# A change to a kernel

A Trainium2 kernel in raw Bass. Each change is traced through the code before it is run; then its result is given, and at the end why.

## The inputs

From the reference program:

~~~python
kernel_name = 'mk_decoder_postln_d1_seqx_r4_ef8fb2'
~~~

The reference program's inputs, by name, type and shape:

~~~text
x: float32 [16, 256, 256]
ctx_1024: float32 [16, 77, 256]
L0_attn_in_w: float32 [512, 256]
L0_attn_in_b: float32 [512]
L0_attn_conv_w: float32 [512, 1, 4]
L0_attn_conv_b: float32 [512]
L0_attn_xp_w: float32 [32, 512]
L0_attn_xp_b: float32 [32]
L0_attn_out_w: float32 [256, 16]
L0_attn_out_b: float32 [256]
L0_xattn_gamma_media: float32 [256]
L0_xattn_beta_media: float32 [256]
L0_xattn_gamma_lat: float32 [256]
L0_xattn_beta_lat: float32 [256]
L0_xattn_Wq: float32 [256, 1024]
L0_xattn_bq: float32 [1024]
L0_xattn_Wkv: float32 [256, 2048]
L0_xattn_bkv: float32 [2048]
L0_xattn_Wo: float32 [1024, 256]
L0_xattn_bo: float32 [256]
L0_ffn_expert_embeddings: float32 [8, 256]
L0_ffn_first_linear: float32 [8, 512, 256]
L0_ffn_second_linear: float32 [8, 256, 512]
~~~

## The kernel

This version passes the check below. Parts that the changes do not touch are left out, as marked.

~~~python
from contextlib import ExitStack
import numpy as np
import concourse.bass as bass
from concourse import mybir
F32 = mybir.dt.float32
F32R = mybir.dt.float32r
U32 = mybir.dt.uint32
ALU = mybir.AluOpType
ACT = mybir.ActivationFunctionType
AX = mybir.AxisListType
P = 128
B, S, D = 16, 256, 256
CTX = 77
H, DH = 8, 128
INNER = H * DH
DI, NST, TAPS = 512, 16, 4
E, I = 8, 512
NTOK = B * S
CAP = NTOK // E
EPS = 1e-5
KD = D // P
NT = S // P
NC = DI // P
KEYS = S + CTX
KCOL = KEYS + KEYS % 2
KT = 3
KROWS = [P, P, CTX]
ROW = D + 4
ST = CAP // P
QSCALE = float(DH) ** -0.5
S0, T0, AVB, WOB, G0 = 0, 2, 4, 5, 6
V_INB, V_CW, V_CB, V_BQ, V_BK, V_BV = 0, 4, 20, 24, 32, 40
V_GM, V_BM, V_GL, V_BL, V_N = 48, 50, 52, 54, 56
UNITS = [
    [("k", 1, "att"), ("v", 1, "att"), ("v", 2, "att")],
    [("k", 2, "att"), ("q", 1, "att"), ("in", 0, "nxt")],
    [("k", 3, "att"), ("in", 1, "nxt"), ("v", 3, "att")],
    [("k", 4, "att"), ("q", 2, "att"), ("v", 4, "att"), ("ctxT", 0, "nxt")],
    [("k", 5, "att"), ("xp", 0, "nxt"), ("v", 5, "att"), ("x2T", 0, "prv")],
    [("k", 6, "att"), ("q", 3, "att"), ("op", 0, "nxt"), ("dots", 0, "prv")],
    [("k", 7, "att"), ("ln", 0, "nxt"), ("ln", 1, "nxt")],
    [("cum", 0, "prv"), ("k", 0, "nxt"), ("q", 0, "nxt"), ("v", 0, "nxt")],
]
FLAT = [u for slot in UNITS for u in slot]
assert len(FLAT) % 2 == 0
def need(eng, sem, value):
    if isinstance(value, int) and value <= 0:
        return
    eng.wait_ge(sem, value)
def at(b, value):
    return isinstance(b, int) and b == value
def build(nc, x, xT, ctxt, in_w, xp_w, out_w, vecs, vec16, Wq, Wkv, Wo, bo, emb, W1, W2, out):
    slots = nc.dram_tensor("slots", (E * CAP + 4 * P, ROW), F32).ap()
    accd = nc.dram_tensor("accd", (NTOK + CAP, D), F32).ap()
    top = ExitStack()
    with top:
        def sb(name, shape, dt=F32, where=top):
            return where.enter_context(nc.sbuf_tensor(name, shape, dt))
        def sem(name):
            return top.enter_context(nc.semaphore(name))
        ps = top.enter_context(nc.psum_tensor("ps", [P, 8, 512], F32))
        ident = sb("ident", [P, P])
        powm = sb("powm", [P, 4])
        one = ExitStack()
        def s1(name, shape, dt=F32):
            return sb(name, shape, dt, one)
# ... lines 67 to 73 left out
        vec = s1("vec", [P, V_N])
# ... lines 75 to 84 left out
        kv_hi = [s1(f"kv_hi{i}", [P, KD, KCOL], F32R) for i in range(2)]
# ... lines 86 to 95 left out
        oT_hi = s1("oT_hi", [P, 2, S], F32R)
        oT_lo = s1("oT_lo", [P, 2, S], F32R)
# ... lines 98 to 103 left out
        hp = s1("hp", [P, NC, S + TAPS - 1])
        cv = s1("cv", [P, NC, S])
        th = s1("th", [P, NC, S])
# ... lines 107 to 114 left out
        lnp = s1("lnp", [P, NT, D])
        x1 = [s1(f"x1_{i}", [P, NT, D]) for i in range(2)]
# ... lines 117 to 126 left out
        full = s1("full", [P, KD, KCOL])
        xb = s1("xb", [P, NT, D])
        c_st = s1("c_st", [P, NT, 6])
        c_mv = s1("c_mv", [P, NT, 2])
        c_vv = s1("c_vv", [P, NT])
        c_rs = s1("c_rs", [P, NT])
        xrow = s1("xrow", [P, NT, ROW])
        x2T = s1("x2T", [P, KD, S])
# ... lines 135 to 153 left out
        def s2(name, shape, dt=F32):
            return sb(name, shape, dt, two)
# ... lines 156 to 172 left out
        LR = 4
        LC = NTOK // (P * LR)
# ... lines 175 to 187 left out
        bvb_set, cvec_mm, cvec_set = sem("bvb_set"), sem("cvec_mm"), sem("cvec_set")
# ... lines 189 to 191 left out
        t_mm, pTh_set, pTl_set, av_mm, oTh_set, oTl_set, wo_mm = (
            sem("t_mm"), sem("pTh_set"), sem("pTl_set"), sem("av_mm"), sem("oTh_set"), sem("oTl_set"), sem("wo_mm"))
        k_mm, kh_set, kl_set = sem("k_mm"), sem("kh_set"), sem("kl_set")
        q_mm, qh_set, ql_set = sem("q_mm"), sem("qh_set"), sem("ql_set")
        v_mm, vh_set, vl_set = sem("v_mm"), sem("vh_set"), sem("vl_set")
        in_mm, hp_set, tap_set, cv_set, th_set, h2_set = (
            sem("in_mm"), sem("hp_set"), sem("tap_set"), sem("cv_set"), sem("th_set"), sem("h2_set"))
        xp_mm, e1_set, ut_set, th2_set, dec_set, gt_set, inp_set, ys_set = (
            sem("xp_mm"), sem("e1_set"), sem("ut_set"), sem("th2_set"), sem("dec_set"), sem("gt_set"),
            sem("inp_set"), sem("ys_set"))
        op_mm, xa_set, ast_set, amv_set, avv_set, ars_set = (
            sem("op_mm"), sem("xa_set"), sem("ast_set"), sem("amv_set"), sem("avv_set"), sem("ars_set"))
        lnp_set, x1p_set, x1_set, ln_mm, lnf_set = (
            sem("lnp_set"), sem("x1p_set"), sem("x1_set"), sem("ln_mm"), sem("lnf_set"))
        xst_set, xmv_set, xvv_set, xrs_set, cxn_set, ctx_mm, cxf_set = (
            sem("xst_set"), sem("xmv_set"), sem("xvv_set"), sem("xrs_set"), sem("cxn_set"), sem("ctx_mm"), sem("cxf_set"))
        kvh_set, kvl_set = sem("kvh_set"), sem("kvl_set")
        xb_set, cst_set, cmv_set, cvv_set, crs_set, x2_set, x2_st = (
            sem("xb_set"), sem("cst_set"), sem("cmv_set"), sem("cvv_set"), sem("crs_set"), sem("x2_set"), sem("x2_st"))
        x2T_mm, x2T_set, dots_mm, m8_set, i8_set, idx_set, mask_set, dd_set, w2u_set, den_set, w1_set = (
            sem("x2T_mm"), sem("x2T_set"), sem("dots_mm"), sem("m8_set"), sem("i8_set"), sem("idx_set"),
            sem("mask_set"), sem("dd_set"), sem("w2u_set"), sem("den_set"), sem("w1_set"))
        route_step, tot_set, cum_mm, seen_set, prod_set, rank_set, slot_set, sc_done = (
            sem("route_step"), sem("tot_set"), sem("cum_mm"), sem("seen_set"), sem("prod_set"), sem("rank_set"),
            sem("slot_set"), sem("sc_done"))
# ... lines 217 to 225 left out
        def need_apart(eng, sem, value):
            need(eng, sem, value)
            if not isinstance(value, int):
                eng.sem_inc(passed, 1)
        def freed(name, idx, b):
            return {
                "k": (kl_set, 8 * b + idx + 1), "q": (ql_set, 4 * b + idx + 1), "v": (vl_set, 6 * b + idx + 1),
                "in": (hp_set, 2 * b + idx + 1), "ctxT": (cxf_set, b + 1), "xp": (inp_set, b + 1),
                "op": (xa_set, b + 1), "ln": (lnf_set, 2 * b + idx + 1), "x2T": (x2T_set, b + 1),
                "dots": (i8_set, 2 * b + 2), "cum": (prod_set, b + 1),
            }[name]
        def batch_of(who, b):
            return {"att": b, "nxt": b + 1, "prv": b - 1}[who]
        def units(slot, have):
            at = sum(len(u) for u in UNITS[:slot])
            return [(*u, at + n) for n, u in enumerate(UNITS[slot]) if u[2] in have]
        def before(place, b, have, had):
            for n in range(place - 2, -1, -2):
                if FLAT[n][2] in have:
                    return freed(FLAT[n][0], FLAT[n][1], batch_of(FLAT[n][2], b))
            for n in range(len(FLAT) - 2 + place % 2, -1, -2):
                if FLAT[n][2] in had:
                    return freed(FLAT[n][0], FLAT[n][1], batch_of(FLAT[n][2], b - 1))
            return None
        def bank(place):
            return ps[:, G0 + place % 2, :]
        def bodies(eng, body):
            nxt, prv, att = {"nxt"}, {"prv"}, {"att"}
            body(-1, 1, nxt, set())
            body(0, 0, att | nxt, nxt)
            with eng.Fori(0, (B - 2) // 2) as i:
                for u in range(2):
                    body(2 * i + 1 + u, (1 + u) % 2, att | nxt | prv, att | nxt if u == 0 else att | nxt | prv)
            body(B - 1, (B - 1) % 2, att | prv, att | nxt | prv)
            body(B, B % 2, prv, att | prv)
        def ap(t):
            return t.bitcast(F32)
# ... lines 263 to 268 left out
        CHUNKS = [(wo_v[:, 4 * c:4 * c + 4, :], 3, c) for c in range(2)]
# ... lines 270 to 272 left out
        def wpart(w, which, k, lo_col, n):
            return w[:, which, 1024 * k + lo_col:1024 * k + lo_col + n]
# ... lines 275 to 298 left out
            def body(b, par, have, had):
                if "nxt" in have and not at(b, -1):
                    a = b + 1
                    need(sp, in_mm, 2 * a)
                    sp.dma_start(xts[:], xT_d[bass.ds(a, 1)].rearrange("o p k s -> (o p) k s")).then_inc(xT_ld, 16)
                    need(sp, cxn_set, a)
                    sp.dma_start(cxs[:], ctxt[bass.ds(a, 1)].rearrange("o p d -> (o p) d")).then_inc(ctx_ld, 16)
                    need(sp, xa_set, a)
                    sp.dma_start(xs[:], x_d[bass.ds(a, 1)].rearrange("o p t d -> (o p) t d")).then_inc(x_ld, 16)
                if "prv" in have:
                    c = b - 1
                    need(sp, x2_set, 2 * c + 2)
                    sp.dma_start(acc_rows[bass.ds(c, 1)].rearrange("o p t d -> (o p) t d"),
                                 xrow[:, :, 0:D]).then_inc(x2_st, 16)
# ... lines 313 to 343 left out
        def _(pe):
            def three(dst, hi1, lo1, hi2, lo2, first, last):
                pe.matmul(dst, hi1, lo2, start=first, stop=False, skip_group_check=True)
                pe.matmul(dst, lo1, hi2, start=False, stop=False, skip_group_check=True)
                return pe.matmul(dst, hi1, hi2, start=False, stop=last, skip_group_check=True)
            def scores(b, h):
                n = 8 * b + h
                need(pe, kl_set, n + 1)
                if h % 2 == 0:
                    need(pe, ql_set, 4 * b + h // 2 + 1)
                need(pe, exp_set, 2 * n)
                for t in range(NT):
                    c = (h % 2) * S + t * P
                    last = three(ps[:, S0 + t, 0:KCOL], q_hi[:, h // 2 % 2, c:c + P], q_lo[:, h // 2 % 2, c:c + P],
                                 k_hi[:, h % 2, :], k_lo[:, h % 2, :], True, True)
                last.then_inc(s_mm, 1)
            def turn(m, ring):
                need(pe, norm_set, 2 * m + 2)
                for j in range(KT):
                    if j == 0:
                        need(pe, pTl_set, 2 * m - 1)
                    if j == 2:
                        need(pe, pTl_set, 2 * m)
                    for t in range(NT):
                        r = KROWS[j]
                        last = pe.transpose(ps[0:r, T0 + j // 2, (j % 2) * S + t * P:(j % 2) * S + t * P + P],
                                            prob[:, ring, t, j * P:j * P + r], ident[:])
                    if j:
                        last.then_inc(t_mm, 1)
            def weighted(m, h, vdone):
                need(pe, pTl_set, 2 * m + 2)
                need(pe, vl_set, vdone)
                need(pe, oTl_set, m)
                for j in range(KT):
                    r, c = KROWS[j], slice(h * DH, (h + 1) * DH)
                    last = three(ps[:, AVB, 0:S], v_hi[0:r, j, c], v_lo[0:r, j, c], pT_hi[0:r, j, :], pT_lo[0:r, j, :],
                                 j == 0, j == KT - 1)
                last.then_inc(av_mm, 1)
            def project(m, h):
                need(pe, oTl_set, m + 1)
                for t in range(NT):
                    c = slice(t * P, (t + 1) * P)
                    last = three(ps[:, WOB, t * D:(t + 1) * D], oT_hi[:, h % 2, c], oT_lo[:, h % 2, c],
                                 w_hi[:, 3, h * D:(h + 1) * D], w_lo[:, 3, h * D:(h + 1) * D],
                                 h == 0 and t == 0, h == H - 1)
                last.then_inc(wo_mm, 1)
            def unit(name, idx, bb, par, g):
# ... lines 391 to 421 left out
                if name == "xp":
                    need(pe, h2_set, 2 * bb + 2)
                    for ct in range(NC):
                        last = pe.matmul(g[0:80, 0:S], xpw[:, ct, :], th[:, ct, :], start=ct == 0, stop=ct == NC - 1)
                    last.then_inc(xp_mm, 1)
                if name == "op":
                    need(pe, ys_set, bb + 1)
# ... lines 429 to 435 left out
                    last.then_inc(ctx_mm, 1)
                if name == "ln":
                    need(pe, lnp_set, 2 * bb + 2)
                    for t in range(NT):
                        last = pe.transpose(g[:, t * P:(t + 1) * P], lnp[:, t, idx * P:(idx + 1) * P], ident[:])
                    last.then_inc(ln_mm, 1)
                if name == "x2T":
                    need(pe, x2_set, 2 * bb + 2)
# ... lines 444 to 470 left out
            def body(b, par, have, had):
                for h in range(H):
                    m = 8 * b + h - 1
                    here = "att" in have
                    prev = here if h else "prv" in have
                    prev2 = here if h > 1 else "prv" in have
                    if here:
                        scores(b, h)
                    if prev:
                        turn(m, (h - 1) % 2)
                    for name, idx, who, place in units(h, have):
                        if free := before(place, b, have, had):
                            need(pe, *free)
                        if at(b, -1) and name == "k":
                            pe.wait_ge(w_lo_set, len(CHUNKS))
                        unit(name, idx, batch_of(who, b), par if who == "att" else 1 - par, bank(place))
                    if at(b, -1) and h == 1:
                        pe.wait_ge(w_lo_set, 2)
                        pe.wait_ge(bvb_set, 1)
                        bvb = cv[:].rearrange("p c s -> p (c s)")
                        for g in range(H):
                            for part in (w_lo, w_hi):
                                pe.matmul(ps[:, AVB, 0:D], bvb[:, g * P:(g + 1) * P],
                                          ap(part[:, 3, g * D:(g + 1) * D]), start=g == 0 and part is w_lo, stop=False)
                        pe.matmul(ps[:, AVB, 0:D], ones[0:1, :], bor[:], start=False, stop=True).then_inc(cvec_mm, 1)
                    if prev:
                        hh = (h - 1) % H
                        bb = b if h else b - 1
                        if at(b, 0) and h == 1:
                            pe.wait_ge(cvec_set, 1)
                        weighted(m, hh, 6 * bb + (3 if hh < 4 else 6))
                    if prev2:
                        if h == 2:
                            need(pe, xb_set, b)
                        project(m - 1, (h - 2) % H)
            bodies(pe, body)
            def rows(e, u, loaded):
                need(pe, xsl_ld[u], loaded)
                need(pe, xtl_set, 2 * e)
                for k in range(KD):
                    for s in range(ST):
                        last = pe.transpose(ps[:, k, s * P:(s + 1) * P], xsl[u][:, s, k * P:(k + 1) * P], ident[:])
                    last.then_inc(xt_mm, 1)
            def inner(e, u):
                need(pe, xtl_set, 2 * e + 2)
                need(pe, wl_set, 2 * e + 2)
                for i in range(I // P):
                    need(pe, hl_set, 4 * e - 3 + i)
                    for k in range(KD):
                        c = slice(k * I + i * P, k * I + (i + 1) * P)
                        last = three(ps[:, 2 + i, :], w1_hi[u][:, c], w1_lo[u][:, c], xs_hi[:, k, :], xs_lo[:, k, :],
                                     k == 0, k == KD - 1)
                    last.then_inc(h_mm, 1)
            def outer(e, u):
                need(pe, hl_set, 4 * e + 4)
                for s in range(ST):
                    if s % 2 == 0:
                        need(pe, yo_set, 4 * e - 2 + s)
                    for i in range(I // P):
                        c = slice(i * D, (i + 1) * D)
                        last = three(ps[:, 6 + s // 2, (s % 2) * D:(s % 2 + 1) * D], h_hi[:, i, s * P:(s + 1) * P],
                                     h_lo[:, i, s * P:(s + 1) * P], w2_hi[u][:, c], w2_lo[u][:, c],
                                     i == 0, i == I // P - 1)
                    if s % 2:
                        last.then_inc(o_mm, 1)
# ... lines 536 to 549 left out
        def _(act):
            IDN = ACT.Identity
            def unit(name, idx, bb, par, g):
                if name == "k":
                    n = 8 * bb + idx
                    need(act, k_mm, n + 1)
                    need(act, s_mm, n - 1)
                    act.activation(k_hi[:, idx % 2, :], g[:, 0:KCOL], IDN,
                                   bias=vec[:, V_BK + idx:V_BK + idx + 1]).then_inc(kh_set, 1)
                if name == "q":
                    n = 4 * bb + idx
                    need(act, q_mm, n + 1)
                    need(act, s_mm, 2 * n - 2)
                    for c in range(2):
                        h = 2 * idx + c
                        last = act.activation(q_hi[:, idx % 2, c * S:(c + 1) * S], g[:, c * S:(c + 1) * S], IDN,
                                              bias=vec[:, V_BQ + h:V_BQ + h + 1])
                    last.then_inc(qh_set, 1)
                if name == "v":
                    j, half = idx % KT, idx // KT
                    need(act, v_mm, 6 * bb + idx + 1)
                    need(act, av_mm, 8 * bb - 4 + 4 * half)
                    act.activation(v_hi[0:KROWS[j], j, half * 512:(half + 1) * 512], g[0:KROWS[j], :],
                                   ACT.Copy).then_inc(vh_set, 1)
                if name == "in":
                    need(act, in_mm, 2 * bb + idx + 1)
                    need(act, cv_set, 2 * bb - 1 + idx)
                    for c in range(2):
                        ct = 2 * idx + c
                        last = act.activation(hp[:, ct, TAPS - 1:], g[:, c * S:(c + 1) * S], IDN,
                                              bias=vec[:, V_INB + ct:V_INB + ct + 1])
                    last.then_inc(hp_set, 1)
                if name == "xp":
                    need(act, xp_mm, bb + 1)
                    act.activation(e1[:], g[0:NST, 0:S], ACT.Exp, bias=v16[:, 0:1], scale=0.5).then_inc(e1_set, 1)
                    need(act, ut_set, bb + 1)
                    act.activation(th2[:], ut[:], ACT.Tanh, scale=0.5).then_inc(th2_set, 1)
                    need(act, e1_set, bb + 1)
                    need(act, ys_set, bb)
                    act.activation(dec[:], e1[:], ACT.Exp, scale=-1.0).then_inc(dec_set, 1)
                if name == "ctxT":
                    need(act, ctx_mm, bb + 1)
                    need(act, kvl_set, 3 * bb - 2)
                    for k in range(KD):
                        last = act.activation(full[:, k, S:KEYS], g[:, k * 80:k * 80 + CTX], IDN,
                                              bias=vec[:, V_BM + k:V_BM + k + 1], scale=vec[:, V_GM + k:V_GM + k + 1])
                    last.then_inc(cxf_set, 1)
                if name == "ln":
                    need(act, ln_mm, 2 * bb + idx + 1)
                    need(act, kvl_set, 3 * bb - 1 + idx)
                    act.activation(full[:, idx, 0:S], g[:, 0:S], IDN, bias=vec[:, V_BL + idx:V_BL + idx + 1],
                                   scale=vec[:, V_GL + idx:V_GL + idx + 1]).then_inc(lnf_set, 1)
                if name == "x2T":
                    need(act, x2T_mm, bb + 1)
                    need(act, dots_mm, bb)
                    act.activation(x2T[:].rearrange("p k s -> p (k s)"), g, ACT.Copy).then_inc(x2T_set, 1)
                if name == "dots":
                    need(act, dd_set, bb + 1)
                    need(act, slot_set, bb)
                    act.activation(w2u[:], dd[:], ACT.Exp).then_inc(w2u_set, 1)
# ... lines 610 to 612 left out
            def body(b, par, have, had):
                for h in range(H):
                    n = 8 * b + h
                    here = "att" in have
                    prev = here if h else "prv" in have
                    if prev:
                        need(act, av_mm, n - 1)
                        need(act, t_mm, 2 * n - 1)
                        act.activation(pT_hi[:, 0:2, :].rearrange("p j s -> p (j s)"), ps[:, T0, :],
                                       ACT.Copy).then_inc(pTh_set, 1)
                        need(act, t_mm, 2 * n)
                        act.activation(pT_hi[0:CTX, 2, :], ps[0:CTX, T0 + 1, 0:S], ACT.Copy).then_inc(pTh_set, 1)
                    if here:
                        need(act, nmx_set, n + 1)
                        need(act, t_mm, 2 * n - 2)
                        for t in range(NT):
                            act.activation(prob[:, h % 2, t, 0:KEYS], ps[:, S0 + t, 0:KEYS], ACT.Exp,
                                           bias=nmx[:, h % 2, t:t + 1], scale=QSCALE,
                                           accum_out=rsum[:, h % 2, t:t + 1]).then_inc(exp_set, 1)
                    if at(b, -1):
                        _, which, half = CHUNKS[h]
                        need(act, raw_ld[h % 2], 16 * (h // 2 + 1))
                        act.activation(w_hi[:, which, 1024 * half:1024 * (half + 1)], raw[:, h % 2, :],
                                       ACT.Copy).then_inc(w_hi_set, 1)
                    for name, idx, who, place in units(h, have):
                        unit(name, idx, batch_of(who, b), par if who == "att" else 1 - par, bank(place))
                    if prev:
                        need(act, av_mm, n)
                        need(act, wo_mm, n - 2)
                        act.activation(oT_hi[:, (h - 1) % 2, :], ps[:, AVB, 0:S], ACT.Copy).then_inc(oTh_set, 1)
                    if h in (2, 3) and "nxt" in have:
                        a, u = b + 1, h - 2
                        need(act, cv_set, 2 * a + u + 1)
                        need(act, xp_mm, a)
                        act.activation(th[:, 2 * u:2 * u + 2, :], cv[:, 2 * u:2 * u + 2, :], ACT.Tanh,
                                       scale=0.5).then_inc(th_set, 1)
            bodies(act, body)
            def parts(e, u):
                need(act, w1r_ld, 16 * e + 16)
                need(act, h_mm, 4 * e - 4)
                act.activation(w1_hi[u][:], w1r[:], ACT.Copy).then_inc(wh_set, 1)
                need(act, w2r_ld, 16 * e + 16)
                need(act, o_mm, 2 * e - 2)
                act.activation(w2_hi[u][:], w2r[:], ACT.Copy).then_inc(wh_set, 1)
            def xparts(e):
                for k in range(KD):
                    need(act, xt_mm, 2 * e + k + 1)
                    need(act, h_mm, 4 * e)
                    act.activation(xs_hi[:, k, :], ps[:, k, :], ACT.Copy).then_inc(xth_set, 1)
            def relu(e):
                for i in range(I // P):
                    need(act, h_mm, 4 * e + i + 1)
                    need(act, o_mm, 2 * e)
                    act.activation(h_hi[:, i, :], ps[:, 2 + i, :], ACT.Relu).then_inc(hh_set, 1)
            def result(e, u):
                need(act, wsl_set, e + 1)
                need(act, add_done, 64 * (e - 1))
                for s in range(ST):
                    if s % 2 == 0:
                        need(act, o_mm, 2 * e + s // 2 + 1)
                    act.activation(yo[u][:, s, :], ps[:, 6 + s // 2, (s % 2) * D:(s % 2 + 1) * D], ACT.Copy,
                                   scale=wsl[u][:, s:s + 1]).then_inc(yo_set, 1)
# ... lines 675 to 702 left out
        def _(dve):
            def minus(dst, src, hi):
                return dve.tensor_tensor(dst, src, ap(hi), ALU.subtract)
            def unit(name, idx, bb, par, g):
# ... lines 707 to 755 left out
                if name == "dots":
# ... lines 757 to 760 left out
                    for t in range(NT):
                        need_apart(dve, m8_set, 2 * bb + t + 1)
                        dve.max_index(i8[:, t, :], m8[:, t, :], g[:, t * E:(t + 1) * E]).then_inc(i8_set, 1)
                    dve.tensor_tensor(dd[:], m8[:, :, 1], m8[:, :, 0], ALU.subtract).then_inc(dd_set, 1)
                    need(dve, i8_set, 2 * bb + 2)
                    dve.tensor_copy(idxf[:], i8[:, :, 0:2]).then_inc(idx_set, 1)
# ... lines 767 to 770 left out
                if name == "cum":
                    need(dve, cum_mm, bb + 1)
                    cum = g[:, 0:NT * E].rearrange("p (t e) -> p t e", e=E)
                    dve.tensor_tensor(prod[:].rearrange("p (t c) e -> p t c e", c=2),
                                      cum.unsqueeze(2).broadcast_to([P, NT, 2, E]), mask[:],
                                      ALU.mult).then_inc(prod_set, 1)
                    need(dve, prod_set, bb + 1)
                    dve.tensor_reduce(rank[:].rearrange("p t c -> p (t c)"), prod[:], AX.X,
                                      ALU.add).then_inc(rank_set, 1)
            def conv(a, u):
                need(dve, hp_set, 2 * a + u + 1)
                for k in range(TAPS):
                    for c in range(2):
                        ct = 2 * u + c
                        w = vec[:, V_CW + 4 * ct + k:V_CW + 4 * ct + k + 1]
                        src = hp[:, ct, k:k + S]
                        if k == 0:
                            op = dve.tensor_scalar(cv[:, ct, :], src, w, vec[:, V_CB + ct:V_CB + ct + 1],
                                                   ALU.mult, ALU.add)
                        else:
                            need(dve, tap_set, 12 * a + 6 * u + 2 * (k - 1) + c + 1)
                            op = dve.scalar_tensor_tensor(out=cv[:, ct, :], in0=src, scalar=w, in1=cv[:, ct, :],
                                                          op0=ALU.mult, op1=ALU.add)
                        if k < TAPS - 1:
                            op.then_inc(tap_set, 1)
                op.then_inc(cv_set, 1)
            def silu(a, u):
                need(dve, th_set, 2 * a + u + 1)
                o = (slice(None), slice(2 * u, 2 * u + 2), slice(None))
                dve.scalar_tensor_tensor(out=th[o], in0=th[o], scalar=1.0, in1=cv[o], op0=ALU.add,
                                         op1=ALU.mult).then_inc(h2_set, 1)
            dve.wait_ge(vec_ld, 16)
            dve.wait_ge(xpr_ld, 16)
# ... lines 804 to 816 left out
            def body(b, par, have, had):
                for h in range(H):
# ... lines 819 to 821 left out
                    if here:
                        need(dve, s_mm, n + 1)
                        dve.tensor_reduce(mx[:, h % 2, :], ps[:, S0:S0 + NT, 0:KEYS], AX.X, ALU.max).then_inc(mx_set, 1)
                        need(dve, mx_set, n + 1)
                        dve.tensor_scalar(nmx[:, h % 2, :], mx[:, h % 2, :], -QSCALE, None,
                                          ALU.mult).then_inc(nmx_set, 1)
                    if prev:
                        need(dve, pTh_set, 2 * n - 1)
                        minus(pT_lo[:, 0:2, :].rearrange("p j s -> p (j s)"), ps[:, T0, :],
                              pT_hi[:, 0:2, :].rearrange("p j s -> p (j s)")).then_inc(pTl_set, 1)
                        need(dve, pTh_set, 2 * n)
                        minus(pT_lo[0:CTX, 2, :], ps[0:CTX, T0 + 1, 0:S], pT_hi[0:CTX, 2, :]).then_inc(pTl_set, 1)
                    if at(b, -1):
                        _, which, half = CHUNKS[h]
                        o = (slice(None), which, slice(1024 * half, 1024 * (half + 1)))
                        need(dve, w_hi_set, h + 1)
                        minus(w_lo[o], raw[:, h % 2, :], w_hi[o]).then_inc(w_lo_set, 1)
                    if h in (3, 4) and "nxt" in have:
                        silu(b + 1, h - 3)
                    todo = units(h, have)
                    for name, idx, who, place in todo[:1]:
                        unit(name, idx, batch_of(who, b), par if who == "att" else 1 - par, bank(place))
                    if here:
                        need(dve, exp_set, 2 * n + 2)
                        dve.reciprocal(rinv[:, h % 2, :], rsum[:, h % 2, :]).then_inc(rinv_set, 1)
                    for name, idx, who, place in todo[1:]:
                        unit(name, idx, batch_of(who, b), par if who == "att" else 1 - par, bank(place))
                    if prev:
                        need(dve, oTh_set, n)
                        minus(oT_lo[:, (h - 1) % 2, :], ps[:, AVB, 0:S], oT_hi[:, (h - 1) % 2, :]).then_inc(oTl_set, 1)
                    if h == 2 and "prv" in have:
                        c = b - 1
                        need(dve, wo_mm, 8 * b)
                        need(dve, x1_set, b)
                        dve.tensor_tensor(xb[:].rearrange("p t d -> p (t d)"), ps[:, WOB, :],
                                          x1[1 - par][:].rearrange("p t d -> p (t d)"), ALU.add).then_inc(xb_set, 1)
                        need(dve, xb_set, b)
                        for t in range(NT):
                            dve.bn_stats(c_st[:, t, :], xb[:, t, :]).then_inc(cst_set, 1)
                        for t in range(NT):
                            need_apart(dve, cst_set, 2 * c + t + 1)
                            dve.bn_aggr(c_mv[:, t, :], c_st[:, t, :]).then_inc(cmv_set, 1)
                        need(dve, cmv_set, 2 * c + 2)
                        dve.tensor_scalar(c_vv[:], c_mv[:, :, 1], EPS, None, ALU.add).then_inc(cvv_set, 1)
                    if h == 3 and "prv" in have:
                        need(dve, crs_set, b)
                        need(dve, x2_st, 16 * (b - 1))
                        need(dve, sc_done, 64 * (b - 1))
                        for t in range(NT):
                            dve.tensor_scalar(xrow[:, t, 0:D], xb[:, t, :], c_mv[:, t, 0:1], c_rs[:, t:t + 1],
                                              ALU.subtract, ALU.mult).then_inc(x2_set, 1)
                    if h in (2, 3) and "nxt" in have:
                        conv(b + 1, h - 2)
                    if h == 2 and "nxt" in have:
                        a = b + 1
                        need(dve, ctx_ld, 16 * a + 16)
# ... lines 878 to 883 left out
                        need(dve, ctx_mm, a)
                        dve.tensor_scalar(cxn[:], cxs[:], x_mv[:, 0:1], x_rs[:], ALU.subtract,
                                          ALU.mult).then_inc(cxn_set, 1)
                    if h == 4 and "nxt" in have:
                        a = b + 1
                        need(dve, cxf_set, a + 1)
                        need(dve, k_mm, 8 * (a - 1))
                        dve.tensor_copy(kv_hi[1 - par][:, :, S:KEYS], full[:, :, S:KEYS]).then_inc(kvh_set, 1)
                    if h == 5 and "nxt" in have:
                        a = b + 1
                        need(dve, ars_set, a + 1)
                        need(dve, ln_mm, 2 * a)
                        for t in range(NT):
                            dve.tensor_scalar(lnp[:, t, :], xa[:, t, :], a_mv[:, t, 0:1], a_rs[:, 1, t:t + 1],
                                              ALU.subtract, ALU.mult).then_inc(lnp_set, 1)
                        for t in range(NT):
                            dve.tensor_scalar(x1[1 - par][:, t, :], xa[:, t, :], a_mv[:, t, 0:1], a_rs[:, 0, t:t + 1],
                                              ALU.subtract, ALU.mult).then_inc(x1p_set, 1)
                    if h == 6 and "nxt" in have:
                        a = b + 1
                        for k in range(KD):
                            need(dve, lnf_set, 2 * a + k + 1)
                            dve.tensor_copy(kv_hi[1 - par][:, k, 0:S], full[:, k, 0:S]).then_inc(kvh_set, 1)
                    if h == 6 and "prv" in have:
                        need(dve, w2u_set, b)
                        dve.tensor_scalar(den[:], w2u[:], 1.0, None, ALU.add).then_inc(den_set, 1)
                        need(dve, den_set, b)
                        dve.reciprocal(wgt[:, :, 0], den[:]).then_inc(w1_set, 1)
                    if at(b, -1) and h == 0:
                        bvb = cv[:].rearrange("p c (g n) -> p (c g) n", n=P)
                        dve.tensor_copy(bvb, vec[:, V_BV:V_BV + H].unsqueeze(2).broadcast_to([P, H, P])
                                        ).then_inc(bvb_set, 1)
                    if at(b, -1) and h == 1:
                        dve.wait_ge(cvec_mm, 1)
                        dve.tensor_copy(cvec[:], ps[:, AVB, 0:D]).then_inc(cvec_set, 1)
            bodies(dve, body)
            def parts(e, u):
                need(dve, wh_set, 2 * e + 1)
                minus(w1_lo[u][:], w1r[:], w1_hi[u][:]).then_inc(wl_set, 1)
                need(dve, wh_set, 2 * e + 2)
                minus(w2_lo[u][:], w2r[:], w2_hi[u][:]).then_inc(wl_set, 1)
            def xparts(e):
                for k in range(KD):
                    need(dve, xth_set, 2 * e + k + 1)
                    minus(xs_lo[:, k, :], ps[:, k, :], xs_hi[:, k, :]).then_inc(xtl_set, 1)
            def relu(e):
                for i in range(I // P):
                    need(dve, hh_set, 4 * e + i + 1)
                    dve.scalar_tensor_tensor(out=h_lo[:, i, :], in0=ps[:, 2 + i, :], scalar=0.0, in1=ap(h_hi[:, i, :]),
                                             op0=ALU.max, op1=ALU.subtract).then_inc(hl_set, 1)
# ... lines 934 to 979 left out
        def _(pool):
# ... lines 981 to 997 left out
            STEPS = 12
# ... lines 999 to 1082 left out
            def add(e, u):
                need(pool, tku_set, e + 1)
                need(pool, add_done, 64 * e)
                for s in range(ST):
                    need_apart(pool, yo_set, 4 * e + s + 1)
                    pool.indirect_dma_start(accd, bass.IndirectOffsetOnAxis(tku[u][:, s:s + 1], 0), yo[u][:, s, :],
                                            None, compute_op=ALU.add).then_inc(add_done, 16)
# ... lines 1090 to 1097 left out
def kernel(**inputs):
# ... lines 1099 to 1101 left out
    def cols(v):
        return v.reshape(-1, P).T
    def blocks(m):
        return m.reshape(-1, P, m.shape[-1]).transpose(1, 0, 2)
# ... lines 1106 to 1131 left out
    for name, a in laid.items():
        a = np.ascontiguousarray(a)
        arrays[f"in_{name}"] = a
        args[name] = nc.dram_tensor(f"in_{name}", a.shape, mybir.dt.from_np(a.dtype), kind="ExternalInput").ap()
    out = nc.dram_tensor("out_0", (NTOK, D), F32, kind="ExternalOutput").ap()
# ... lines 1137 to 1140 left out
~~~

## The check

Each version is built for the chip and then run in the instruction-level simulator with its race detector on. The run must end, and the outputs must be finite and agree with the reference within bounds. A version can fail by a data race, a semaphore race, a deadlock, NaN or inf, wrong values, a read of memory that it has not written, or a refusal by the build. The simulator fills memory that was never written with NaN and refuses most reads of bytes that still belong to an earlier tile.

## Change 1, to the kernel above

~~~diff
--- before.py
+++ after.py
@@ -28,21 +28,21 @@
 ROW = D + 4
 ST = CAP // P
 QSCALE = float(DH) ** -0.5
-S0, T0, AVB, WOB, G0 = 0, 2, 4, 5, 6
+S0, T0, AVB, WOB, G0, NG = 0, 2, 3, 4, 5, 3
 V_INB, V_CW, V_CB, V_BQ, V_BK, V_BV = 0, 4, 20, 24, 32, 40
 V_GM, V_BM, V_GL, V_BL, V_N = 48, 50, 52, 54, 56
 UNITS = [
-    [("k", 1, "att"), ("v", 1, "att"), ("v", 2, "att")],
-    [("k", 2, "att"), ("q", 1, "att"), ("in", 0, "nxt")],
-    [("k", 3, "att"), ("in", 1, "nxt"), ("v", 3, "att")],
+    [("k", 1, "att"), ("v", 1, "att"), ("v", 2, "att"), ("in", 0, "nxt")],
+    [("k", 2, "att"), ("q", 1, "att"), ("in", 1, "nxt")],
+    [("k", 3, "att"), ("v", 3, "att")],
     [("k", 4, "att"), ("q", 2, "att"), ("v", 4, "att"), ("ctxT", 0, "nxt")],
-    [("k", 5, "att"), ("xp", 0, "nxt"), ("v", 5, "att"), ("x2T", 0, "prv")],
+    [("k", 5, "att"), ("v", 5, "att"), ("xp", 0, "nxt"), ("x2T", 0, "prv")],
     [("k", 6, "att"), ("q", 3, "att"), ("op", 0, "nxt"), ("dots", 0, "prv")],
-    [("k", 7, "att"), ("ln", 0, "nxt"), ("ln", 1, "nxt")],
+    [("k", 7, "att"), ("ln", 0, "nxt")],
     [("cum", 0, "prv"), ("k", 0, "nxt"), ("q", 0, "nxt"), ("v", 0, "nxt")],
 ]
 FLAT = [u for slot in UNITS for u in slot]
-assert len(FLAT) % 2 == 0
+assert len(FLAT) % NG == 0
 def need(eng, sem, value):
     if isinstance(value, int) and value <= 0:
         return
@@ -231,7 +231,7 @@
             return {
                 "k": (kl_set, 8 * b + idx + 1), "q": (ql_set, 4 * b + idx + 1), "v": (vl_set, 6 * b + idx + 1),
                 "in": (hp_set, 2 * b + idx + 1), "ctxT": (cxf_set, b + 1), "xp": (inp_set, b + 1),
-                "op": (xa_set, b + 1), "ln": (lnf_set, 2 * b + idx + 1), "x2T": (x2T_set, b + 1),
+                "op": (xa_set, b + 1), "ln": (lnf_set, 2 * b + 2), "x2T": (x2T_set, b + 1),
                 "dots": (i8_set, 2 * b + 2), "cum": (prod_set, b + 1),
             }[name]
         def batch_of(who, b):
@@ -240,15 +240,15 @@
             at = sum(len(u) for u in UNITS[:slot])
             return [(*u, at + n) for n, u in enumerate(UNITS[slot]) if u[2] in have]
         def before(place, b, have, had):
-            for n in range(place - 2, -1, -2):
+            for n in range(place - NG, -1, -NG):
                 if FLAT[n][2] in have:
                     return freed(FLAT[n][0], FLAT[n][1], batch_of(FLAT[n][2], b))
-            for n in range(len(FLAT) - 2 + place % 2, -1, -2):
+            for n in range(len(FLAT) - NG + place % NG, -1, -NG):
                 if FLAT[n][2] in had:
                     return freed(FLAT[n][0], FLAT[n][1], batch_of(FLAT[n][2], b - 1))
             return None
         def bank(place):
-            return ps[:, G0 + place % 2, :]
+            return ps[:, G0 + place % NG, :]
         def bodies(eng, body):
             nxt, prv, att = {"nxt"}, {"prv"}, {"att"}
             body(-1, 1, nxt, set())
@@ -364,6 +364,7 @@
                         need(pe, pTl_set, 2 * m - 1)
                     if j == 2:
                         need(pe, pTl_set, 2 * m)
+                        need(pe, oTl_set, m)
                     for t in range(NT):
                         r = KROWS[j]
                         last = pe.transpose(ps[0:r, T0 + j // 2, (j % 2) * S + t * P:(j % 2) * S + t * P + P],
@@ -436,8 +437,10 @@
                     last.then_inc(ctx_mm, 1)
                 if name == "ln":
                     need(pe, lnp_set, 2 * bb + 2)
-                    for t in range(NT):
-                        last = pe.transpose(g[:, t * P:(t + 1) * P], lnp[:, t, idx * P:(idx + 1) * P], ident[:])
+                    for k in range(KD):
+                        for t in range(NT):
+                            last = pe.transpose(g[:, k * S + t * P:k * S + (t + 1) * P],
+                                                lnp[:, t, k * P:(k + 1) * P], ident[:])
                     last.then_inc(ln_mm, 1)
                 if name == "x2T":
                     need(pe, x2_set, 2 * bb + 2)
@@ -476,6 +479,8 @@
                     prev2 = here if h > 1 else "prv" in have
                     if here:
                         scores(b, h)
+                    if at(b, 0) and h == 1:
+                        pe.wait_ge(cvec_set, 1)
                     if prev:
                         turn(m, (h - 1) % 2)
                     for name, idx, who, place in units(h, have):
@@ -496,8 +501,6 @@
                     if prev:
                         hh = (h - 1) % H
                         bb = b if h else b - 1
-                        if at(b, 0) and h == 1:
-                            pe.wait_ge(cvec_set, 1)
                         weighted(m, hh, 6 * bb + (3 if hh < 4 else 6))
                     if prev2:
                         if h == 2:
@@ -573,7 +576,7 @@
                                    ACT.Copy).then_inc(vh_set, 1)
                 if name == "in":
                     need(act, in_mm, 2 * bb + idx + 1)
-                    need(act, cv_set, 2 * bb - 1 + idx)
+                    need(act, cv_set, 4 * bb - 2 + 2 * idx)
                     for c in range(2):
                         ct = 2 * idx + c
                         last = act.activation(hp[:, ct, TAPS - 1:], g[:, c * S:(c + 1) * S], IDN,
@@ -595,10 +598,12 @@
                                               bias=vec[:, V_BM + k:V_BM + k + 1], scale=vec[:, V_GM + k:V_GM + k + 1])
                     last.then_inc(cxf_set, 1)
                 if name == "ln":
-                    need(act, ln_mm, 2 * bb + idx + 1)
-                    need(act, kvl_set, 3 * bb - 1 + idx)
-                    act.activation(full[:, idx, 0:S], g[:, 0:S], IDN, bias=vec[:, V_BL + idx:V_BL + idx + 1],
-                                   scale=vec[:, V_GL + idx:V_GL + idx + 1]).then_inc(lnf_set, 1)
+                    need(act, ln_mm, bb + 1)
+                    need(act, kvl_set, 3 * bb)
+                    for k in range(KD):
+                        act.activation(full[:, k, 0:S], g[:, k * S:(k + 1) * S], IDN,
+                                       bias=vec[:, V_BL + k:V_BL + k + 1],
+                                       scale=vec[:, V_GL + k:V_GL + k + 1]).then_inc(lnf_set, 1)
                 if name == "x2T":
                     need(act, x2T_mm, bb + 1)
                     need(act, dots_mm, bb)
@@ -615,6 +620,12 @@
                     n = 8 * b + h
                     here = "att" in have
                     prev = here if h else "prv" in have
+                    if h in (2, 4) and "nxt" in have:
+                        a, u = b + 1, h // 2 - 1
+                        need(act, cv_set, 4 * a + 2 * u + 2)
+                        need(act, xp_mm, a)
+                        act.activation(th[:, 2 * u:2 * u + 2, :], cv[:, 2 * u:2 * u + 2, :], ACT.Tanh,
+                                       scale=0.5).then_inc(th_set, 1)
                     if prev:
                         need(act, av_mm, n - 1)
                         need(act, t_mm, 2 * n - 1)
@@ -640,12 +651,6 @@
                         need(act, av_mm, n)
                         need(act, wo_mm, n - 2)
                         act.activation(oT_hi[:, (h - 1) % 2, :], ps[:, AVB, 0:S], ACT.Copy).then_inc(oTh_set, 1)
-                    if h in (2, 3) and "nxt" in have:
-                        a, u = b + 1, h - 2
-                        need(act, cv_set, 2 * a + u + 1)
-                        need(act, xp_mm, a)
-                        act.activation(th[:, 2 * u:2 * u + 2, :], cv[:, 2 * u:2 * u + 2, :], ACT.Tanh,
-                                       scale=0.5).then_inc(th_set, 1)
             bodies(act, body)
             def parts(e, u):
                 need(act, w1r_ld, 16 * e + 16)
@@ -777,23 +782,19 @@
                     need(dve, prod_set, bb + 1)
                     dve.tensor_reduce(rank[:].rearrange("p t c -> p (t c)"), prod[:], AX.X,
                                       ALU.add).then_inc(rank_set, 1)
-            def conv(a, u):
-                need(dve, hp_set, 2 * a + u + 1)
+            def conv(a, ct):
+                need(dve, hp_set, 2 * a + ct // 2 + 1)
                 for k in range(TAPS):
-                    for c in range(2):
-                        ct = 2 * u + c
-                        w = vec[:, V_CW + 4 * ct + k:V_CW + 4 * ct + k + 1]
-                        src = hp[:, ct, k:k + S]
-                        if k == 0:
-                            op = dve.tensor_scalar(cv[:, ct, :], src, w, vec[:, V_CB + ct:V_CB + ct + 1],
-                                                   ALU.mult, ALU.add)
-                        else:
-                            need(dve, tap_set, 12 * a + 6 * u + 2 * (k - 1) + c + 1)
-                            op = dve.scalar_tensor_tensor(out=cv[:, ct, :], in0=src, scalar=w, in1=cv[:, ct, :],
-                                                          op0=ALU.mult, op1=ALU.add)
-                        if k < TAPS - 1:
-                            op.then_inc(tap_set, 1)
-                op.then_inc(cv_set, 1)
+                    w = vec[:, V_CW + 4 * ct + k:V_CW + 4 * ct + k + 1]
+                    src = hp[:, ct, k:k + S]
+                    if k == 0:
+                        op = dve.tensor_scalar(cv[:, ct, :], src, w, vec[:, V_CB + ct:V_CB + ct + 1],
+                                               ALU.mult, ALU.add)
+                    else:
+                        need(dve, tap_set, 12 * a + 3 * ct + k)
+                        op = dve.scalar_tensor_tensor(out=cv[:, ct, :], in0=src, scalar=w, in1=cv[:, ct, :],
+                                                      op0=ALU.mult, op1=ALU.add)
+                    op.then_inc(tap_set if k < TAPS - 1 else cv_set, 1)
             def silu(a, u):
                 need(dve, th_set, 2 * a + u + 1)
                 o = (slice(None), slice(2 * u, 2 * u + 2), slice(None))
@@ -836,25 +837,36 @@
                         o = (slice(None), which, slice(1024 * half, 1024 * (half + 1)))
                         need(dve, w_hi_set, h + 1)
                         minus(w_lo[o], raw[:, h % 2, :], w_hi[o]).then_inc(w_lo_set, 1)
-                    if h in (3, 4) and "nxt" in have:
-                        silu(b + 1, h - 3)
+                    if h in (2, 4) and "nxt" in have:
+                        silu(b + 1, h // 2 - 1)
+                    if h == 1 and "nxt" in have:
+                        conv(b + 1, 0)
+                    if h == 2 and "prv" in have:
+                        c = b - 1
+                        need(dve, wo_mm, 8 * b)
+                        need(dve, x1_set, b)
+                        dve.tensor_tensor(xb[:].rearrange("p t d -> p (t d)"), ps[:, WOB, :],
+                                          x1[1 - par][:].rearrange("p t d -> p (t d)"), ALU.add).then_inc(xb_set, 1)
+                    if h == 3 and "prv" in have:
+                        need(dve, crs_set, b)
+                        need(dve, x2_st, 16 * (b - 1))
+                        need(dve, sc_done, 64 * (b - 1))
+                        for t in range(NT):
+                            dve.tensor_scalar(xrow[:, t, 0:D], xb[:, t, :], c_mv[:, t, 0:1], c_rs[:, t:t + 1],
+                                              ALU.subtract, ALU.mult).then_inc(x2_set, 1)
+                    if h == 4 and "nxt" in have:
+                        a = b + 1
+                        need(dve, cxf_set, a + 1)
+                        need(dve, k_mm, 8 * (a - 1))
+                        dve.tensor_copy(kv_hi[1 - par][:, :, S:KEYS], full[:, :, S:KEYS]).then_inc(kvh_set, 1)
                     todo = units(h, have)
                     for name, idx, who, place in todo[:1]:
                         unit(name, idx, batch_of(who, b), par if who == "att" else 1 - par, bank(place))
                     if here:
                         need(dve, exp_set, 2 * n + 2)
                         dve.reciprocal(rinv[:, h % 2, :], rsum[:, h % 2, :]).then_inc(rinv_set, 1)
-                    for name, idx, who, place in todo[1:]:
-                        unit(name, idx, batch_of(who, b), par if who == "att" else 1 - par, bank(place))
-                    if prev:
-                        need(dve, oTh_set, n)
-                        minus(oT_lo[:, (h - 1) % 2, :], ps[:, AVB, 0:S], oT_hi[:, (h - 1) % 2, :]).then_inc(oTl_set, 1)
                     if h == 2 and "prv" in have:
                         c = b - 1
-                        need(dve, wo_mm, 8 * b)
-                        need(dve, x1_set, b)
-                        dve.tensor_tensor(xb[:].rearrange("p t d -> p (t d)"), ps[:, WOB, :],
-                                          x1[1 - par][:].rearrange("p t d -> p (t d)"), ALU.add).then_inc(xb_set, 1)
                         need(dve, xb_set, b)
                         for t in range(NT):
                             dve.bn_stats(c_st[:, t, :], xb[:, t, :]).then_inc(cst_set, 1)
@@ -863,15 +875,13 @@
                             dve.bn_aggr(c_mv[:, t, :], c_st[:, t, :]).then_inc(cmv_set, 1)
                         need(dve, cmv_set, 2 * c + 2)
                         dve.tensor_scalar(c_vv[:], c_mv[:, :, 1], EPS, None, ALU.add).then_inc(cvv_set, 1)
-                    if h == 3 and "prv" in have:
-                        need(dve, crs_set, b)
-                        need(dve, x2_st, 16 * (b - 1))
-                        need(dve, sc_done, 64 * (b - 1))
-                        for t in range(NT):
-                            dve.tensor_scalar(xrow[:, t, 0:D], xb[:, t, :], c_mv[:, t, 0:1], c_rs[:, t:t + 1],
-                                              ALU.subtract, ALU.mult).then_inc(x2_set, 1)
-                    if h in (2, 3) and "nxt" in have:
-                        conv(b + 1, h - 2)
+                    for name, idx, who, place in todo[1:]:
+                        unit(name, idx, batch_of(who, b), par if who == "att" else 1 - par, bank(place))
+                    if prev:
+                        need(dve, oTh_set, n)
+                        minus(oT_lo[:, (h - 1) % 2, :], ps[:, AVB, 0:S], oT_hi[:, (h - 1) % 2, :]).then_inc(oTl_set, 1)
+                    if h in (1, 2, 3) and "nxt" in have:
+                        conv(b + 1, h)
                     if h == 2 and "nxt" in have:
                         a = b + 1
                         need(dve, ctx_ld, 16 * a + 16)
@@ -884,23 +894,18 @@
                         need(dve, ctx_mm, a)
                         dve.tensor_scalar(cxn[:], cxs[:], x_mv[:, 0:1], x_rs[:], ALU.subtract,
                                           ALU.mult).then_inc(cxn_set, 1)
-                    if h == 4 and "nxt" in have:
-                        a = b + 1
-                        need(dve, cxf_set, a + 1)
-                        need(dve, k_mm, 8 * (a - 1))
-                        dve.tensor_copy(kv_hi[1 - par][:, :, S:KEYS], full[:, :, S:KEYS]).then_inc(kvh_set, 1)
                     if h == 5 and "nxt" in have:
                         a = b + 1
                         need(dve, ars_set, a + 1)
-                        need(dve, ln_mm, 2 * a)
+                        need(dve, ln_mm, a)
                         for t in range(NT):
                             dve.tensor_scalar(lnp[:, t, :], xa[:, t, :], a_mv[:, t, 0:1], a_rs[:, 1, t:t + 1],
                                               ALU.subtract, ALU.mult).then_inc(lnp_set, 1)
+                    if h == 6 and "nxt" in have:
+                        a = b + 1
                         for t in range(NT):
                             dve.tensor_scalar(x1[1 - par][:, t, :], xa[:, t, :], a_mv[:, t, 0:1], a_rs[:, 0, t:t + 1],
                                               ALU.subtract, ALU.mult).then_inc(x1p_set, 1)
-                    if h == 6 and "nxt" in have:
-                        a = b + 1
                         for k in range(KD):
                             need(dve, lnf_set, 2 * a + k + 1)
                             dve.tensor_copy(kv_hi[1 - par][:, k, 0:S], full[:, k, 0:S]).then_inc(kvh_set, 1)
~~~

### Trace

1. Hunks in order.
- Bank constants: T0=2, AVB=3, WOB=4, G0=5, NG=3. `UNITS` is reordered ("in" 0 to slot 0, "in" 1 to slot 1, one "ln").
- `freed`, `before`, `bank`: the ring becomes three banks, 5 to 7; "ln" frees at `lnf_set` 2b+2.
- `turn`: a wait on `oTl_set` m is added before j=2.
- PE "ln": both k halves go into one bank, with one `ln_mm`.
- PE `cvec_set` wait moves ahead of `turn`.
- ACT: "in" waits on `cv_set` 4bb-2+2idx; "ln" handles both k; the Tanh moves to the start of h=2 and h=4.
- DVE: `conv` works per channel tile ct, with `cv_set` at four per batch. `silu` moves to h=2 and h=4. conv 0 runs early in h=1, and conv 1, 2, 3 run late in h=1, 2, 3. The xb add, xrow, kv_hi context copy and x1 move.

2. Ring length. The slot sizes are 4, 3, 2, 4, 4, 4, 2, 4, so FLAT has 27 entries and 27 % 3 = 0. Slot starts are 0, 4, 7, 9, 13, 17, 21, 23. Place 0 (k1) looks back to place 24, which is k0 of the same batch's data. Place 3 ("in" 0) looks back to place 0. Place 16 (x2T) looks back to 13 (k5), and 18 (q3) to 15 (xp, `inp_set`). At b=-1, "in" 0 finds no predecessor and "in" 1 at place 6 waits for `hp_set` 1. The sequence is consistent.

3. Can the third key tile and the AV product spoil each other in bank 3, both at columns 0:256? For m=1, `turn` waits for `oTl_set` 1 before j=2, so the DVE read of head 0 from AVB is done; ACT's read precedes it through `oTh_set`. `weighted` then waits on `pTl_set` 2m+2 = 4, which follows both reads of T0+1. For m=64 the counts are 64 and 130, the same shape. The reuse is ordered.

4. Does that new wait close a cycle? At PE step h, `turn(m)` with m=8b+h-1 wants `oTl_set` m, made by DVE at the end of step h-1. That step needs `weighted(m-1)` and units from PE step h-1, all issued earlier. No cycle appears here.

5. Prologue use of bank 3: at b=-1, PE writes AVB for cvec, and DVE reads it before `cvec_set`. The first `turn` is at b=0, h=1, and `pe.wait_ge(cvec_set, 1)` now stands before it. That use of the bank is protected.

6. `conv` counts. For a=0: ct 0 gives `tap_set` 1..3, and its waits are 12a+3ct+k = 1, 2, 3. ct 3 waits for 10, 11, 12. `cv_set` reaches 2 at the end of h=1 and 4 at h=3. ACT's Tanh wants 4a+2 at h=2 and 4a+4 at h=4, so each is met by an earlier DVE step. Overwriting hp for batch 1 waits for `cv_set` 2 and 4, after the readers of each pair. PE's xp in slot 4 waits for `h2_set` 2, and both silu calls precede the DVE units of h=4. These numbers agree.

7. "ln" in one bank: k*256+t*128 covers columns 0..511, exactly 2 KiB. ACT waits on `ln_mm` bb+1 and `kvl_set` 3bb, then raises `lnf_set` twice; DVE lnp waits for `ln_mm` a, the previous batch's transposes. The counts match the single increment.

8. Who else uses `cv`, now that conv starts in h=1? The prologue does: at b=-1, h=0, DVE executes `dve.tensor_copy(bvb, ...)` with `bvb = cv[:].rearrange("p c (g n) -> p (c g) n", n=P)`, then `bvb_set`. PE reads it at b=-1, h=1: `pe.matmul(ps[:, AVB, 0:D], bvb[:, g * P:(g + 1) * P], ...)` for g=0..7, ending in `cvec_mm`. Here g=0,1 cover `cv[:, 0, :]` and g=2,3 cover `cv[:, 1, :]`.

9. Is the overwrite after those reads? Before the change, the first conv was in h=2, after `dve.wait_ge(cvec_mm, 1)` at the end of DVE h=1. Now the DVE order in h=1 is: `minus(w_lo[o], ...)` raising `w_lo_set` to 2; `conv(0, 0)`; the units; `conv(0, 1)`; and only then `dve.wait_ge(cvec_mm, 1)`. The first conv's only wait is `hp_set` 1, raised by ACT in its h=0 unit "in" 0 after `in_mm` 1. PE issued that `in_mm` in its own h=0, before the bvb matmuls.

10. On the other side, PE waits for `w_lo_set` 2 and `bvb_set` 1 before the cvec matmuls. Both can be satisfied right as DVE reaches `conv(0, 0)`. DVE's first conv operation writes `cv[:, 0, :]` while PE's g=0,1 reads of those 256 columns are free to run at the same time. Neither a `cvec_mm` wait nor any later PE signal precedes the write. `tap_set` waits inside conv concern only DVE. For ct 1, the hp wait is again `hp_set` 1, so `cv[:, 1, :]` is equally exposed. The Trainium skill's architecture overview says the engines run in parallel and synchronize only through semaphores, so the textual order of the two bodies gives nothing.

11. Could the partly omitted DVE `unit` supply an order? For the ct 0 write, `conv(b + 1, 0)` stands ahead of `todo`, so no unit of h=1 comes between. The only unit in slot 0 at b=-1 is "in" 0, whose PE work precedes the cvec matmuls; a wait there cannot prove them complete without stalling on work that itself needs `w_lo_set` 2 from DVE h=1. The finding stands on printed lines.

12. Remaining moves. The xb add at h=2 wants `wo_mm` 8b, raised by PE's project at h=1, so it is reachable early. The context copy at h=4 wants `cxf_set` from slot 3. The x1 write at h=6 precedes its next reader at h=2 of the following body. The code that raises `crs_set` is partly left out and is not judged.

13. Forecast: the sequence completes its waits, but the prologue has unordered accesses to `cv`: PE's bvb reads against DVE's `conv(0, 0)` and `conv(0, 1)` writes. This missing order exists on every schedule and lies in the first body. Wrong cvec values could follow, but the race is met first.

Verdict before the run: it fails with a data race (chance of passing: 4 in 100).

### Result

The version failed with a data race.

~~~text
RaceCondition: Single-core race (core 0)
WRITE(cv) without proper synchronization with prior op WRITE(cv) which is DVE instruction #12, but this WRITE is only synchronized with DVE instructions through #10.
Prior Instruction I-4306 : DVE TensorCopy out=[dt.float32@cv_set:[[1024, 128], [1, 1024]]] in=[dt.float32@vec_set+40:[[56, 128], [1, 8], [0, 128]]]  update:S[bvb_set]++1
Current Instruction I-4310 : DVE TensorScalarPtr wait:S[hp_set]>=1 out=[dt.float32@cv_set:[[1024, 128], [1, 256]]] in=[dt.float32@hp_set:[[1036, 128], [1, 256]], dt.float32@vec_set+4:[[56, 128], [1, 1]], dt.float32@vec_set+20:[[56, 128], [1, 1]]] op0=AluOpType.mult reverse0=False op1=AluOpType.add reverse1=False apply_transpose=False is_tensor_scalar_addr=False is_scalar_tensor_tensor=False is_tensor_tensor_scan=False negate_second_output=False  update:S[tap_set]++1
~~~

## Trying a fix

Steps 8 to 11 found this. The message names `cv`: DVE's `bvb` TensorCopy, instruction 12, against the first write of `conv(0, 0)`, ordered only through 10 by `hp_set` 1. `cvec_mm` 1 covers that write through `bvb_set`, and PE's reads too, so it must precede the conv.

~~~diff
--- before.py
+++ after.py
@@ -841,4 +841,6 @@
                         silu(b + 1, h // 2 - 1)
                     if h == 1 and "nxt" in have:
+                        if at(b, -1):
+                            dve.wait_ge(cvec_mm, 1)
                         conv(b + 1, 0)
                     if h == 2 and "prv" in have:
~~~

`cvec_mm` 1 follows all `bvb` reads, and PE starts those only after `bvb_set` 1, so both hazards on `cv` close. The new risk is a deadlock, yet PE needs only `w_lo_set` 2, which DVE raises just before, and `hp_set` 1 from ACT for its "in" 1 unit. The later wait on `cvec_mm` is then already met. A second fault in the moved `xb`, `xrow` or ring code, partly left out, remains possible but less likely. Chance of passing: 85 in 100.

The patched version passed the check.

The run confirms that `cvec_mm` 1 before `conv(0, 0)` is enough in the simulator; it was not run on a chip. The patch cures the fault, giving up only the prologue overlap of `conv(0, 0)`, and of `conv(0, 1)` behind it, with PE's matmuls. Moving the `cvec_mm` block ahead of the conv would also do. The message does not tie #10 to `hp_set`. "PE needs only" is false: `pe.wait_ge(bvb_set, 1)` stands there too.

## Why change 1 failed

The rule is the message's: an overlapping write needs synchronization even when both instructions are DVE's. In the kernel before the change the first conv stood in h=2, after `dve.wait_ge(cvec_mm, 1)`, and that one wait ordered both the broadcast and PE's reads of it.

A chip could be harmed too: conv can overwrite columns that PE is still reading, since the overview page of the Trainium skill says engines synchronize only through semaphores.

The trace in hindsight. Steps 8 to 10 decided it, and they hold. One detail of step 12 is false: body b writes `x1[1 - par]` for batch b+1, and the xb add at h=2 of the next body reads the other buffer, so the xb add that reads this write stands at h=2 two bodies later; the verdict does not rest on it. The trace pairs PE's reads with DVE's writes; the message names the earlier DVE copy and the DVE conv write, a pair that the trace did not consider. The missing wait is the same. Step 11 discusses slot 0, but the unit between `conv(0, 0)` and `conv(0, 1)` is "in" 1 of slot 1; PE issues its work before the cvec matmuls too. The patched version keeps the three-bank ring, the `oTl_set` wait and the new conv counts, so the simulator accepts those. No second fault showed.

To carry over. When a compute step is moved earlier, check whether its output buffer is also prologue scratch, and whether a wait it used to follow ordered both the scratch write, on the same engine too, and the other engine's reads.
